# A change to a kernel

A Trainium2 kernel in raw Bass. Each change is traced through the code before it is run; then its result is given, and at the end why.

## The inputs

From the reference program:

~~~python
kernel_name = 'mk_gnn_preln_d4_gnn_r32_11d26d'
~~~

The reference program's inputs, by name, type and shape:

~~~text
x: float32 [3125, 128]
src: int32 [103125]
dst: int32 [103125]
edge_attr_32: float32 [103125, 32]
edge_weight: float32 [103125]
L0_gnn_W1: float32 [128, 288]
L0_gnn_b1: float32 [128]
L0_gnn_W2: float32 [128, 128]
L0_gnn_b2: float32 [128]
L0_gnn_Wu: float32 [128, 128]
L0_gnn_bu: float32 [128]
L0_gnn_gamma: float32 [128]
L0_gnn_beta: float32 [128]
L1_gnn_W1l: float32 [256, 128]
L1_gnn_W1r: float32 [256, 128]
L1_gnn_b1: float32 [256]
L1_gnn_W2l: float32 [48, 256]
L1_gnn_W2r: float32 [48, 256]
L1_gnn_b2: float32 [48]
L1_gnn_W3l: float32 [128, 48]
L1_gnn_W3r: float32 [128, 48]
L1_gnn_b3: float32 [128]
L2_gnn_Wl: float32 [3, 128, 128]
L2_gnn_bl: float32 [3, 128]
L2_gnn_Wr: float32 [3, 128, 128]
L3_gnn_W1: float32 [128, 128]
L3_gnn_b1: float32 [128]
L3_gnn_W2: float32 [128, 128]
L3_gnn_b2: float32 [128]
~~~

## The kernel

This version passes the check below. Parts that the changes do not touch are left out, as marked.

~~~python
from contextlib import ExitStack
import concourse.bass as bass
from concourse import mybir
F32 = mybir.dt.float32
F16 = mybir.dt.float16
BF16 = mybir.dt.bfloat16
I32 = mybir.dt.int32
ALU = mybir.AluOpType
ACT = mybir.ActivationFunctionType
AX = mybir.AxisListType
P = 128
N = 3125
E = 103125
D = 128
ED = 32
NT = (N + P - 1) // P
NPAD = NT * P
W = 16
J = (N + W - 1) // W
NCOL = J * W
CH = 5
BLK = CH * P
CP = -(-(E + BLK) // P)
CP += CP % 2
EPAD = CP * P
# ... lines 26 to 32 stand in the diff
SLABS = 3
H1, M2 = 2 * D, 48
# ... lines 35 to 103 stand in the diff
                def step(ins):
# ... lines 105 to 130 stand in the diff
                def step(ins):
# ... lines 132 to 225 stand in the diff
        adj, psum = d["adj"], d["psum"]
        rec = sb("win_rec", [P, S, CH * REC], F32)
        lhs = sb("lhs", [ED + W, 2, BLK], F32)
        rhs = sb("rhs", [ED + W, S, D], F32)
# ... lines 230 to 239 stand in the diff
        deg_win = sb("deg_win", [4, S, W], F32)
# ... lines 241 to 247 stand in the diff
        lhs_in = [new(f"lhs_in{s}") for s in range(S)]
        gathered = [new(f"gathered{s}") for s in range(S)]
        agg_stored = [new(f"agg_stored{s}") for s in range(S)]
# ... lines 251 to 253 left out
        relued, adj_out, agg_out = new("relued"), new("adj_out"), new("agg_out")
# ... lines 255 to 258 left out
        def weights_of(u):
            return psum[:, 2 + u % 2, 0:NKEY]
# ... lines 261 to 278 left out
        with nc.Block() as block:
# ... lines 280 to 311 left out
            def _(pool):
# ... lines 313 to 318 left out
                nc.gpsimd.iota(iota_lo[:, :], [[1, P]], base=0, channel_multiplier=0,
                               allow_small_or_imprecise_dtypes=True).then_inc(consts, 1)
                nc.gpsimd.iota(iota_key[:, :], [[1, NKEY]], base=0, channel_multiplier=0,
                               allow_small_or_imprecise_dtypes=True).then_inc(consts, 1)
                def gather(j, s):
                    await_count(pool, rec_in[s], uses(j, s, 16) + 16)
                    await_count(pool, sums, j - S + 1)
                    for k in range(CH):
                        at = k * REC + R_SRC
                        nc.gpsimd.indirect_dma_start(
# ... lines 329 to 334 stand in the diff
            def _(dve):
                def one_hots(j, s):
                    u = s % 2
                    row = rec[:, s, :].rearrange("p (k c) -> p k c", c=REC)
                    await_count(dve, rec_in[s], uses(j, s, 16) + 16)
                    await_count(dve, multiplied, j - 1)
# ... lines 341 to 356 stand in the diff
                                                ALU.is_equal)
# ... lines 358 to 360 left out
                    nc.vector.tensor_tensor(hot_db[:, s], lhs_d, rhs_d, ALU.is_equal).then_inc(hots, 1)
                    await_count(dve, lhs_in[s], uses(j, s, 48) + 48)
                    nc.vector.tensor_scalar(lhs[ED:ED + W, s % 2, :], dst_row[ED:ED + W, s % 2, :],
                                            dst_of[ED:ED + W, bass.ds(j, 1)], None, ALU.is_equal).then_inc(hot_t, 1)
                def add(j, s):
# ... lines 366 to 368 left out
                    nc.vector.tensor_tensor(out, psum[:, 4:6, :].rearrange("p b f -> p (b f)")[:, 0:BLK], out,
                                            ALU.add).then_inc(summed, 1)
                def step(j, s):
# ... lines 372 to 378 stand in the diff
            @block.scalar
            def _(act):
                def relu_of(j, s):
                    await_count(act, summed, j + 1)
                    nc.scalar.activation(msg[:, s], msg[:, s], ACT.Relu).then_inc(relued, 1)
                def matrix_out(j, s):
# ... lines 385 to 402 stand in the diff
                def step(j, s):
                    weigh(j, s)
                    if not isinstance(j, int) or j > 1:
                        sums_out(j - 2, before(before(s)))
                    if not isinstance(j, int) or j > 0:
                        matrix_out(j - 1, before(s))
                        relu_of(j - 1, before(s))
# ... lines 410 to 416 left out
            def _(pe):
                def multiply(j, s):
                    u = s % 2
                    await_count(pe, hots, j + 1)
                    await_count(pe, adj_out, j - 1)
                    for k in range(CH):
                        nc.tensor.matmul(counts_of(s), hot_lo[:, u, k, 0, :], hot_key[:, u, k, :],
# ... lines 424 to 432 stand in the diff
                    for k in range(CH):
# ... lines 434 to 436 left out
                    await_count(pe, agg_out, j - 1)
# ... lines 438 to 447 left out
                def step(j, s):
                    multiply(j, s)
                    if not isinstance(j, int) or j > 0:
                        sum_up(j - 1, before(s))
                with pe.If(d["crowded"]["PE"] < 1):
                    pe.wait_ge(w_in, 16 * S)
                    by_window(pe, step)
# ... lines 455 to 461 stand in the diff
        def sem(name):
            return new("any_" + name)
        psum = d["psum"]
        rec = sb("rec", [P, CH * REC], F32)
        lhs = sb("lhs", [ED + W, BLK], F32)
        rhs = sb("rhs", [ED + W, D], F32)
        dst_row = sb("dst_row", [ED + W, BLK], F32)
# ... lines 469 to 474 stand in the diff
        hot_key = sb("hot_key", [P, CH, NKEY], BF16)
        matrix = sb("matrix", [P, 2, NKEY], F32)
        agg_win = sb("agg_win", [P, W], F32)
        deg_win = sb("deg_win", [4, W], F32)
# ... lines 479 to 481 left out
        iota_lo = sb("iota_lo", [P, P], BF16)
        iota_key = sb("iota_key", [P, NKEY], F16)
        consts, w_in, loaded, gathered = sem("consts"), sem("w_in"), sem("loaded"), sem("gathered")
        hots, multiplied, relued, sums = sem("hots"), sem("multiplied"), sem("relued"), sem("sums")
        rec_in, p_stored = sem("rec_in"), sem("p_stored")
        block_done, cleared, stored, out_free = sem("block_done"), sem("cleared"), sem("stored"), sem("out_free")
        dve_step, pace = sem("dve_step"), sem("pace")
# ... lines 489 to 491 left out
        with nc.Block() as block:
            @block.sync
            def _(sp):
                with sp.If(d["crowded"]["SP"] >= 1):
# ... lines 496 to 498 left out
                    with sp.Fori(0, J) as j:
# ... lines 500 to 514 left out
                        sp.dma_start(d["agg"][:, bass.ds(j * W, W)], agg_win[:, :]).then_inc(stored, 16)
                        sp.dma_start(d["deg"][:, bass.ds(j * W, W)], deg_win[:, :]).then_inc(stored, 16)
                        await_count(sp, stored, (j + 1) * 64)
                        sp.sem_inc(out_free, 1)
            @block.gpsimd
            def _(pool):
                with pool.If(d["crowded"]["Pool"] >= 1):
                    for out, pattern, base, rows in (
                            (key0, [[NKEY, J]], 0, 0), (dst_of, [[W, J]], -ED, 1), (iota_d, [[NT, W]], 0, 0),
# ... lines 524 to 529 stand in the diff
                        await_count(pool, rec_in, (r + 1) * 16)
                        for k in range(CH):
                            at = k * REC + R_SRC
# ... lines 533 to 540 left out
                    pool.sem_inc(block_done, 1)
            @block.vector
            def _(dve):
                def block_of(j, n):
                    steps = [0]
                    def link(ins):
                        steps[0] += 1
                        ins.then_inc(dve_step, 1)
# ... lines 549 to 561 stand in the diff
                                                 ALU.subtract))
# ... lines 563 to 569 left out
                    dve.sem_inc(hots, 1)
# ... lines 571 to 583 left out
                    nc.vector.tensor_tensor(agg_win[:, :], agg_win[:, :], psum[:, 6, 0:W], ALU.add)
                    nc.vector.tensor_tensor(deg_win[:, :], deg_win[:, :], psum[0:4, 7, 0:W], ALU.add)
# ... lines 586 to 592 stand in the diff
                            nc.vector.memset(out, 0.0).then_inc(cleared, 1)
                        await_count(dve, cleared, (j + 1) * 3)
                        with dve.Fori(0, R) as r:
                            block_of(j, j * R + r)
            @block.tensor
            def _(pe):
                with pe.If(d["crowded"]["PE"] >= 1):
                    with pe.Fori(0, J) as j:
                        with pe.Fori(0, R) as r:
# ... lines 602 to 617 left out
                            await_count(pe, relued, n + 1)
# ... lines 619 to 622 left out
def counts_slab(d):
    return d["adj"][:, :, :].rearrange("p t n -> p (t n)").bitcast(F32)[:, 0:SLABS * WG * NKEY].rearrange(
# ... lines 625 to 642 stand in the diff
        self.stats = sb(name + "_stats", [P, GT, 6], F32)
        self.mv = sb(name + "_mv", [P, GT, 2], F32)
        self.std = sb(name + "_std", [P, GT], F32)
        self.varied, self.rooted = new(name + "_varied"), new(name + "_rooted")
# ... lines 647 to 660 left out
    def on_scalar(self, act, eps, c):
        n = len(tiles_of(c))
        act.wait_ge(self.varied, c + 1)
        self.nc.scalar.activation(self.std[:, 0:n], self.mv[:, 0:n, 1], ACT.Sqrt,
                                  bias=eps[:, 0:1]).then_inc(self.rooted, 1)
def schedule(lag=1):
    steps = [("sum", 0)]
    for c in range(1, G - 1):
        steps += [("sum", c), ("tail", c - 1)]
# ... lines 670 to 675 stand in the diff
        self.rows = 2 * width if width == M2 else width
        self.taken = [(0, 2 * width), (2 * width, 2 * width)] if width == M2 else [(q * width, width)
                                                                               for q in range(number)]
    def clear(self, nc, pool, cleared):
        nc.gpsimd.memset(self.of(3, slice(0, NT)), 0.0).then_inc(cleared, 1)
# ... lines 681 to 683 left out
class Split:
    def __init__(self, nc, new, name, v, parts, squares=None, trash=None):
        self.nc, self.v, self.parts, self.squares, self.trash = nc, v, parts, squares, trash
        self.given, self.relued, self.hi = new(name + "_given"), new(name + "_relued"), new(name + "_hi")
        self.rest, self.mid, self.done = new(name + "_rest"), new(name + "_mid"), new(name + "_cut")
        self.squared = new(name + "_squared")
    def on_scalar(self, act, c):
# ... lines 691 to 704 stand in the diff
            self.nc.scalar.copy(self.parts.of(1, tiles), v).then_inc(self.mid, 1)
# ... lines 706 to 721 left out
        def sb(name, shape, dt):
            return ctx.enter_context(nc.sbuf_tensor(name, shape, dt))
        psum, ident, ones = d["psum"], d["ident"], d["ones"]
# ... lines 725 to 729 left out
        h0 = sb("h0_in", [P, GT, D], F32)
# ... lines 731 to 738 left out
        w_in, deg_in, cleared = new("t_w_in"), new("t_deg_in"), new("t_cleared")
# ... lines 740 to 742 left out
        y_ready, x_ready, x_stored, normed = new("t_y"), new("t_x"), new("t_x_stored"), new("t_normed")
# ... lines 744 to 853 left out
class Layer:
    def __init__(self, nc, new, d, name, ctx, parts):
        self.nc, self.d, self.name, self.ctx, self.parts = nc, d, name, ctx, parts
        self.new = lambda n: new(name + "_" + n)
        self.psum, self.ident, self.ones = d["psum"], d["ident"], d["ones"]
        self.aggT = self.sb("aggT", [P, 2, GT * P], F32)
        self.hT = self.sb("hT", [P, 2, GT * P], F32)
        self.summed, self.agg_sb, self.agg_read = self.new("summed"), self.new("agg_sb"), self.new("agg_read")
        self.ht_psum, self.ht_sb = self.new("ht_psum"), self.new("ht_sb")
        self.w_in, self.counts_in, self.h_copied = self.new("w_in"), self.new("counts_in"), self.new("h_copied")
        self.dve_sem, self.u_psum, self.combined = self.new("dve"), self.new("u_psum"), self.new("combined")
    def sb(self, name, shape, dt):
        return self.ctx.enter_context(self.nc.sbuf_tensor(self.name + "_" + name, shape, dt))
# ... lines 867 to 877 left out
        m, rows = min(WG, J - c * WG), self.parts.rows
# ... lines 879 to 885 left out
        copy = h_copy(self.d)
# ... lines 887 to 900 left out
        nc, adj, parts = self.nc, self.d["adj"], self.parts
# ... lines 902 to 920 left out
    def copy_sums(self, act, c):
        n, rows = min(GT * P, NCOL - c * GT * P), self.parts.rows
# ... lines 923 to 929 stand in the diff
        n, rows = len(tiles_of(c)) * P, self.parts.rows
# ... lines 931 to 937 stand in the diff
    bank = banks[c % len(banks)]
    for i, t in enumerate(tiles_of(c)):
        for q, (at, width) in enumerate(parts.taken):
            last = nc.tensor.matmul(d["psum"][0:width, bank, i * P:(i + 1) * P], parts.tiles[:, t, at:at + width],
                                    d["ident_b"][:, :], start=(q == 0), stop=(q == len(parts.taken) - 1))
    last.then_inc(ht_psum, 1)
# ... lines 944 to 946 left out
        psum = L.psum
# ... lines 948 to 951 left out
        h1, b1, v, z = d["h1"], d["b1_wide"], d["y_group"], d["z"]
        out = d["h_out"]
        relued, t_psum, t_sb, yz_psum = L.new("relued"), L.new("t_psum"), L.new("t_sb"), L.new("yz_psum")
        given, hi, rest, mid, done = L.new("given"), L.new("hi"), L.new("rest"), L.new("mid"), L.new("cut")
# ... lines 956 to 1087 left out
        psum, z = L.psum, d["z"]
# ... lines 1089 to 1139 left out
        psum, rows = L.psum, 2 * M2
# ... lines 1141 to 1144 left out
        x_in, x_ready, x_stored, normed = L.new("x_in"), L.new("x_ready"), L.new("x_stored"), L.new("normed")
# ... lines 1146 to 1221 left out
        psum = L.psum
# ... lines 1223 to 1230 left out
        x_in, x_ready, x_stored, normed = L.new("x_in"), L.new("x_ready"), L.new("x_stored"), L.new("normed")
# ... lines 1232 to 1321 left out
def weighted_layers(nc, new, d):
    SL = SLABS
    with ExitStack() as ctx:
        def sb(name, shape, dt):
            return ctx.enter_context(nc.sbuf_tensor("wl_" + name, shape, dt))
        def sem(name):
            return new("wl_" + name)
        psum, ident = d["psum"], d["ident"]
# ... lines 1330 to 1335 left out
        b = [sb("b1", [P, D], F32), free_a[:, 2 * GT * D:2 * GT * D + D]]
        hT = free_b[:, 0:GT * P]
        aggT = free_b[:, GT * P:3 * GT * P].rearrange("p (a n) -> p a n", a=2)
        def hT_of(m):
            return aggT[:, m % 2] if m < G else hT
# ... lines 1341 to 1349 left out
        w_in, slab_in = sem("w_in"), [sem(f"slab_in{i}") for i in range(SL)]
        ht_psum, ht_sb, p_psum, scaled = sem("ht_psum"), sem("ht_sb"), sem("p_psum"), sem("scaled")
        summed, agg_sb, t_psum, combined, relued = (sem("summed"), sem("agg_sb"), sem("t_psum"), sem("combined"),
                                                    sem("relued"))
        x_in, x_ready, stored = sem("x_in"), sem("x_ready"), sem("stored")
        dve_sem = sem("dve")
        with nc.Block() as block:
# ... lines 1357 to 1444 left out
            def _(act):
                def copy_t(m):
                    n = len(tiles_of(m % G)) * P
                    act.wait_ge(ht_psum, m + 1)
                    if m > G:
# ... lines 1450 to 1456 stand in the diff
                    act.wait_ge(summed, n + 1)
                    if n >= 2:
                        act.wait_ge(t_psum, n - 1)
                    nc.scalar.copy(aggT[:, n % 2, 0:m], psum[:, 0, 0:m]).then_inc(agg_sb, 1)
# ... lines 1461 to 1535 left out
        def new(name):
            held.append(nc.alloc_semaphore(name=name))
            return held[-1]
# ... lines 1539 to 1545 left out
        d["psum"] = ctx.enter_context(nc.psum_tensor("psum", [P, 8, 512], F32))
# ... lines 1547 to 1597 left out
        for layer, which, out in flow:
# ... lines 1599 to 1641 left out
~~~

## The check

Each version is built for the chip and then run in the instruction-level simulator with its race detector on. The run must end, and the outputs must be finite and agree with the reference within bounds. A version can fail by a data race, a semaphore race, a deadlock, NaN or inf, wrong values, a read of memory that it has not written, or a refusal by the build. The simulator fills memory that was never written with NaN and refuses most reads of bytes that still belong to an earlier tile.

## Change 1, to the kernel above

~~~diff
--- before.py
+++ after.py
@@ -26,7 +26,9 @@
 NKEY = W * NT
 FAR = 4000
 REC = 8
-R_KEY, R_D25, R_LO, R_W1, R_W2, R_W3, R_ONE, R_SRC = range(REC)
+R_KEY, R_D25, R_LO, R_W1, R_W2, R_W, R_UNUSED, R_SRC = range(REC)
+UP = 2048.0
+W_MOST = 30.0
 GT = 4
 G = (NT + GT - 1) // GT
 WG = GT * P // W
@@ -35,69 +37,99 @@
 UNROLL = 7
 LN_EPS = 1e-5
 L2_EPS = 1e-12
+def tiles_of(c):
+    return range(c * GT, min((c + 1) * GT, NT))
+def linker(eng, sem):
+    count = [0]
+    def link(ins):
+        count[0] += 1
+        ins.then_inc(sem, 1)
+        eng.wait_ge(sem, count[0])
+    return link
+def group_ap(dram, c):
+    t0, t1 = tiles_of(c)[0], tiles_of(c)[-1] + 1
+    return dram[t0 * P:t1 * P, :].rearrange("(t p) f -> p t f", p=P)
 def prepare(nc, new, d):
     with ExitStack() as ctx:
         def sb(name, shape, dt):
             return ctx.enter_context(nc.sbuf_tensor(name, shape, dt))
+        psum, ident, ones = d["psum"], d["ident"], d["ones"]
         dst_i = sb("dst_i", [P, CP], I32)
         nxt_i = sb("nxt_i", [P, CP], I32)
         src_i = sb("src_i", [P, CP], I32)
         hi_i = sb("hi_i", [P, CP], I32)
         lo_i = sb("lo_i", [P, CP], I32)
-        win = sb("win", [P, CP], F16)
-        win_next = sb("win_next", [P, CP], F16)
-        junk = sb("junk", [P, 2, CP], F16)
+        bad = sb("bad", [P, CP], F16)
         w_sb = sb("w_sb", [P, CP], F32)
-        w_rest = sb("w_rest", [P, CP], F32)
-        w_hi = sb("w_hi", [P, CP], BF16)
-        w_mid = sb("w_mid", [P, CP], BF16)
+        w_up = sb("w_up", [P, CP], F32)
+        hi_f = sb("hi_f", [P, CP], F32)
+        w_hi = sb("w_hi", [P, CP], F16)
+        w_lo = sb("w_lo", [P, CP], F16)
         dst_f = sb("dst_f", [P, CP], F32)
         rec = sb("rec", [P, CP, REC], F32)
-        counts = sb("counts", [P, J + 2], F32)
-        thresholds = sb("thresholds", [P, J + 1], F32)
-        ones = sb("prep_ones", [P, P], F32)
-        starts_f = sb("starts_f", [1, J + 2], F32)
+        first = sb("first", [P, 2 * P], F32)
+        first_col = sb("first_col", [P, 2], F32)
+        before = sb("before", [P, 2 * P], F32)
+        row_of = sb("row_of", [P, 2], F32)
+        row_i = sb("row_i", [P, 2], I32)
+        dst_rows = sb("search_rows", [P, 2, CP], I32)
+        lower = sb("lower", [P, 2, CP], F16)
+        within = sb("within", [P, 2], F32)
+        start_col = sb("start_col", [P, 2], F32)
+        bad_sum = sb("bad_sum", [P, 1], F32)
+        starts_f = sb("starts_f", [1, 2 * P + 1], F32)
         over = sb("over", [1, J], F32)
+        over_sum = sb("over_sum", [1, 2], F32)
         x = sb("x_all", [P, NT, D], F32)
         h = sb("h0_all", [P, NT, D], F32)
-        pq = sb("pq", [P, 2, NT, D], F32)
-        hT = sb("hT", [P, 2, P], F32)
+        pq = sb("pq", [P, NT, 2, D], F32)
+        hT = sb("prep_hT", [P, 2, GT * P], F32)
         w_ab = sb("w_ab", [D, 2 * D], F32)
         b1 = sb("b1_row", [1, D], F32)
         stats = sb("stats", [P, NT, 6], F32)
         mv = sb("mv", [P, NT, 2], F32)
         std = sb("std", [P, NT], F32)
         rstd = sb("rstd", [P, NT], F32)
-        eps = sb("prep_eps", [P, 1], F32)
-        edges_in, x_in, w_in = new("edges_in"), new("x_in"), new("wab_in")
-        shifted, counted = new("shifted"), new("counted")
-        recs, pool_step = new("recs_built"), new("pool_step")
-        consts = new("prep_consts")
-        started, start_row, over_row = new("starts_psum"), new("start_row"), new("over_row")
+        dst_in, edges_in, w_in = new("dst_in"), new("edges_in"), new("wab_in")
+        x_in = [new(f"x_in{c}") for c in range(G)]
+        shifted, recs, pool_step, dve_step = new("shifted"), new("recs_built"), new("pool_step"), new("prep_dve")
+        firsts, begun, rows_psum, rows_ready, rows_in = (new("firsts"), new("begun"), new("rows_psum"),
+                                                         new("rows_ready"), new("rows_in"))
+        start_cols, starts_psum = new("start_cols"), new("starts_psum")
         varied, stded, normed, h_ready = new("varied"), new("stded"), new("normed"), new("h_ready")
         ht_psum, ht_sb, pq_psum, pq_sb = new("ht_psum"), new("ht_sb"), new("pq_psum"), new("pq_sb")
         stored = new("prep_stored")
-        compared = new("windows_compared")
-        dve_step = new("prep_dve_step")
+        def normalise(dve, step, c):
+            t0, t1 = tiles_of(c)[0], tiles_of(c)[-1] + 1
+            dve.wait_ge(stded, c + 1)
+            step(nc.vector.reciprocal(rstd[:, t0:t1], std[:, t0:t1]))
+            for t in tiles_of(c):
+                last = nc.vector.tensor_scalar(h[:, t, :], x[:, t, :], mv[:, t, 0:1], rstd[:, t:t + 1],
+                                               ALU.subtract, ALU.mult)
+            last.then_inc(normed, 1)
         with nc.Block() as block:
             @block.sync
             def _(sp):
-                for dst, src in ((dst_i, d["dst"][0:EPAD]), (nxt_i, d["dst"][1:EPAD + 1]),
-                                 (src_i, d["src"][0:EPAD]), (w_sb, d["w"][0:EPAD])):
+                for dst, src in ((dst_i, d["dst"][0:EPAD]), (nxt_i, d["dst"][1:EPAD + 1])):
+                    sp.dma_start(dst[:, :], src.rearrange("(p c) -> p c", p=P)).then_inc(dst_in, 16)
+                for c in range(G):
+                    t = slice(tiles_of(c)[0], tiles_of(c)[-1] + 1)
+                    sp.dma_start(x[:, t], group_ap(d["x"], c)).then_inc(x_in[c], 16)
+                for dst, src in ((src_i, d["src"][0:EPAD]), (w_sb, d["w"][0:EPAD])):
                     sp.dma_start(dst[:, :], src.rearrange("(p c) -> p c", p=P)).then_inc(edges_in, 16)
-                sp.dma_start(x[:, :, :], d["x"].rearrange("(t p) f -> p t f", p=P)).then_inc(x_in, 16)
                 sp.dma_start(w_ab[:, 0:D], d["L0_W1"][0:D, :]).then_inc(w_in, 16)
                 sp.dma_start(w_ab[:, D:2 * D], d["L0_W1"][D:2 * D, :]).then_inc(w_in, 16)
                 sp.dma_start(b1[:, :], d["L0_b1"].rearrange("(a f) -> a f", a=1)).then_inc(w_in, 16)
+                for c in range(G):
+                    t = slice(tiles_of(c)[0], tiles_of(c)[-1] + 1)
+                    sp.wait_ge(pq_sb, c + 1)
+                    sp.dma_start(group_ap(d["h0"], c), h[:, t]).then_inc(stored, 16)
+                    sp.dma_start(group_ap(d["P"], c), pq[:, t, 0]).then_inc(stored, 16)
+                    sp.dma_start(group_ap(d["Q"], c), pq[:, t, 1]).then_inc(stored, 16)
                 sp.wait_ge(recs, 1)
                 sp.dma_start(d["records"].rearrange("(p c) k -> p c k", p=P), rec[:, :, :]).then_inc(stored, 16)
                 sp.dma_start(d["dst_row"].rearrange("(p c) -> p c", p=P), dst_f[:, :]).then_inc(stored, 16)
-                sp.wait_ge(h_ready, NT)
-                sp.dma_start(d["h0"].rearrange("(t p) f -> p t f", p=P), h[:, :, :]).then_inc(stored, 16)
-                sp.wait_ge(pq_sb, NT)
-                sp.dma_start(d["P"].rearrange("(t p) f -> p t f", p=P), pq[:, 0]).then_inc(stored, 16)
-                sp.dma_start(d["Q"].rearrange("(t p) f -> p t f", p=P), pq[:, 1]).then_inc(stored, 16)
-                sp.wait_ge(stored, 80)
+                sp.wait_ge(stored, 16 * (3 * G + 2))
             @block.gpsimd
             def _(pool):
                 steps = [0]
@@ -105,26 +137,25 @@
                     steps[0] += 1
                     ins.then_inc(pool_step, 1)
                     pool.wait_ge(pool_step, steps[0])
-                nc.gpsimd.memset(ones[:, :], 1.0).then_inc(consts, 1)
-                nc.gpsimd.memset(eps[:, :], LN_EPS).then_inc(consts, 1)
-                nc.gpsimd.iota(thresholds[:, :], [[1, J + 1]], base=0, channel_multiplier=0,
-                               allow_small_or_imprecise_dtypes=True).then_inc(consts, 1)
-                nc.gpsimd.memset(rec[:, :, R_ONE], 1.0)
-                pool.wait_ge(edges_in, 64)
-                nc.gpsimd.tensor_copy(rec[:, :, R_SRC].bitcast(I32), src_i[:, :])
+                nc.gpsimd.iota(first[:, :], [[W, 2 * P]], base=0, channel_multiplier=0,
+                               allow_small_or_imprecise_dtypes=True).then_inc(firsts, 1)
+                nc.gpsimd.iota(first_col[:, :], [[W * P, 2]], base=0, channel_multiplier=W,
+                               allow_small_or_imprecise_dtypes=True).then_inc(firsts, 1)
+                pool.wait_ge(rows_ready, 1)
+                for half in range(2):
+                    nc.gpsimd.indirect_dma_start(
+                        dst_rows[:, half, :], None, d["dst"][0:EPAD].rearrange("(p c) -> p c", p=P),
+                        bass.IndirectOffsetOnAxis(ap=row_i[:, half:half + 1], axis=0)).then_inc(rows_in, 16)
                 step(nc.gpsimd.tensor_copy(dst_f[:, :], dst_i[:, :]))
                 step(nc.gpsimd.tensor_scalar(rec[:, :, R_D25], dst_f[:, :], float(NT), None, ALU.mult))
-                step(nc.gpsimd.tensor_copy(w_hi[:, :], w_sb[:, :]))
-                nc.gpsimd.tensor_copy(rec[:, :, R_W1], w_hi[:, :])
-                step(nc.gpsimd.tensor_tensor(w_rest[:, :], w_sb[:, :], w_hi[:, :], ALU.subtract))
-                step(nc.gpsimd.tensor_copy(w_mid[:, :], w_rest[:, :]))
-                nc.gpsimd.tensor_copy(rec[:, :, R_W2], w_mid[:, :])
-                step(nc.gpsimd.tensor_tensor(rec[:, :, R_W3], w_rest[:, :], w_mid[:, :], ALU.subtract))
+                pool.wait_ge(edges_in, 32)
+                nc.gpsimd.tensor_copy(rec[:, :, R_SRC].bitcast(I32), src_i[:, :])
                 pool.wait_ge(shifted, 1)
                 nc.gpsimd.tensor_copy(rec[:, :, R_LO], lo_i[:, :])
-                step(nc.gpsimd.tensor_copy(w_rest[:, :], hi_i[:, :]))
-                step(nc.gpsimd.tensor_tensor(rec[:, :, R_KEY], rec[:, :, R_D25], w_rest[:, :], ALU.add))
+                step(nc.gpsimd.tensor_copy(hi_f[:, :], hi_i[:, :]))
+                step(nc.gpsimd.tensor_tensor(rec[:, :, R_KEY], rec[:, :, R_D25], hi_f[:, :], ALU.add))
                 pool.drain().then_inc(recs, 1)
+                pool.wait_ge(rows_in, 32)
             @block.vector
             def _(dve):
                 steps = [0]
@@ -132,94 +163,112 @@
                     steps[0] += 1
                     ins.then_inc(dve_step, 1)
                     dve.wait_ge(dve_step, steps[0])
-                dve.wait_ge(x_in, 16)
-                for t in range(NT):
-                    last = nc.vector.bn_stats(stats[:, t, :], x[:, t, :])
-                step(last)
-                for t in range(NT):
-                    last = nc.vector.bn_aggr(mv[:, t, :], stats[:, t, :])
-                last.then_inc(varied, 1)
-                dve.wait_ge(edges_in, 64)
+                dve.wait_ge(firsts, 2)
+                dve.wait_ge(dst_in, 32)
+                nc.vector.tensor_copy(bad_sum[:, :], dst_i[:, 0:1]).then_inc(dve_step, 1)
+                steps[0] += 1
+                dve.wait_ge(dve_step, steps[0])
+                nc.vector.tensor_scalar(before[:, :], first[:, :], bad_sum[:, 0:1], None, ALU.is_gt).then_inc(begun, 1)
+                dve.wait_ge(rows_psum, 1)
+                step(nc.vector.tensor_scalar(row_of[:, :], psum[:, 7, 0:2], 1.0, 0.0, ALU.subtract, ALU.max))
+                nc.vector.tensor_copy(row_i[:, :], row_of[:, :]).then_inc(rows_ready, 1)
+                for c in range(G):
+                    dve.wait_ge(x_in[c], 16)
+                    for t in tiles_of(c):
+                        last = nc.vector.bn_stats(stats[:, t, :], x[:, t, :])
+                    step(last)
+                    for t in tiles_of(c):
+                        last = nc.vector.bn_aggr(mv[:, t, :], stats[:, t, :])
+                    last.then_inc(varied, 1)
+                    if c >= 1:
+                        normalise(dve, step, c - 1)
+                normalise(dve, step, G - 1)
+                dve.wait_ge(edges_in, 32)
                 nc.vector.tensor_scalar(lo_i[:, :], src_i[:, :], P - 1, None, ALU.bitwise_and)
                 step(nc.vector.tensor_scalar(hi_i[:, :], src_i[:, :], 7, None, ALU.logical_shift_right))
                 dve.sem_inc(shifted, 1)
-                dve.wait_ge(stded, 1)
-                step(nc.vector.reciprocal(rstd[:, :], std[:, :]))
-                for t in range(NT):
-                    nc.vector.tensor_scalar(h[:, t, :], x[:, t, :], mv[:, t, 0:1], rstd[:, t:t + 1],
-                                            ALU.subtract, ALU.mult).then_inc(normed, 1)
-                dve.wait_ge(pool_step, 1)
-                step(nc.vector.tensor_scalar(dst_i[:, :], dst_i[:, :], 4, None, ALU.logical_shift_right))
-                nc.vector.tensor_copy(win[:, :], dst_i[:, :])
-                step(nc.vector.tensor_scalar(nxt_i[:, :], nxt_i[:, :], 4, None, ALU.logical_shift_right))
-                step(nc.vector.tensor_copy(win_next[:, :], nxt_i[:, :]))
-                step(nc.vector.tensor_tensor(junk[:, 0], win_next[:, :], win[:, :], ALU.is_lt))
-                step(nc.vector.reduce_sum(counts[:, J + 1:J + 2], junk[:, 0], axis=AX.X))
-                dve.wait_ge(consts, 3)
-                dve.sem_inc(compared, 2)
-                with dve.Fori(0, J // 14) as i:
-                    for k in range(14):
-                        dve.wait_ge(compared, i * 14 + (k + 1))
-                        nc.vector.tensor_scalar(junk[:, k % 2], win[:, :], thresholds[:, bass.ds(i * 14 + k, 1)], 0.0,
-                                                       ALU.is_lt, ALU.add, accum_out=counts[:, bass.ds(i * 14 + k, 1)]
-                                                       ).then_inc(compared, 1)
-                dve.wait_ge(compared, J + 2)
-                step(nc.vector.tensor_scalar(junk[:, 0], win[:, :], float(J), 0.0, ALU.is_lt, ALU.add,
-                                        accum_out=counts[:, J:J + 1]))
-                dve.drain().then_inc(counted, 1)
-                dve.wait_ge(started, 1)
-                step(nc.vector.tensor_copy(starts_f[:, :], d["psum"][0:1, 7, 0:J + 2]))
+                nc.vector.tensor_copy(rec[:, :, R_W], w_sb[:, :])
+                nc.vector.memset(rec[:, :, R_UNUSED], 0.0)
+                step(nc.vector.tensor_scalar(w_up[:, :], w_sb[:, :], UP, None, ALU.mult))
+                step(nc.vector.tensor_copy(w_hi[:, :], w_up[:, :]))
+                nc.vector.tensor_copy(rec[:, :, R_W1], w_hi[:, :])
+                step(nc.vector.tensor_tensor(w_lo[:, :], w_up[:, :], w_hi[:, :], ALU.subtract))
+                nc.vector.tensor_copy(rec[:, :, R_W2], w_lo[:, :])
+                step(nc.vector.tensor_tensor(bad[:, :], nxt_i[:, :], dst_i[:, :], ALU.is_lt))
+                step(nc.vector.scalar_tensor_tensor(out=bad[:, :], in0=w_sb[:, :], scalar=W_MOST, in1=bad[:, :],
+                                                    op0=ALU.is_gt, op1=ALU.add))
+                step(nc.vector.scalar_tensor_tensor(out=bad[:, :], in0=w_sb[:, :], scalar=-W_MOST, in1=bad[:, :],
+                                                    op0=ALU.is_lt, op1=ALU.add))
+                step(nc.vector.reduce_sum(bad_sum[:, :], bad[:, :], axis=AX.X))
+                dve.wait_ge(rows_in, 32)
+                for half in range(2):
+                    last = nc.vector.tensor_scalar(lower[:, half], dst_rows[:, half], first_col[:, half:half + 1], 0.0,
+                                                   ALU.is_lt, ALU.add, accum_out=within[:, half:half + 1])
+                step(last)
+                nc.vector.scalar_tensor_tensor(out=start_col[:, :], in0=row_of[:, :], scalar=float(CP),
+                                               in1=within[:, :], op0=ALU.mult, op1=ALU.add).then_inc(start_cols, 1)
+                dve.wait_ge(starts_psum, 1)
+                step(nc.vector.tensor_copy(starts_f[:, :], psum[0:1, 6, 0:2 * P + 1]))
                 nc.vector.tensor_copy(d["starts"][0:1, 0:J + 1], starts_f[:, 0:J + 1])
                 step(nc.vector.tensor_tensor(over[:, :], starts_f[:, 1:J + 1], starts_f[:, 0:J], ALU.subtract))
                 step(nc.vector.tensor_scalar(over[:, :], over[:, :], float(BLK), None, ALU.is_gt))
-                step(nc.vector.reduce_sum(starts_f[:, 0:1], over[:, :], axis=AX.X))
-                step(nc.vector.tensor_tensor(starts_f[:, 1:2], starts_f[:, 0:1], starts_f[:, J + 1:J + 2], ALU.add))
-                step(nc.vector.tensor_copy(d["starts"][0:1, J + 1:J + 2], starts_f[:, 1:2]))
-            def copy_pq(act, t):
-                act.wait_ge(pq_psum, t + 1)
-                nc.scalar.copy(pq[:, :, t, :], d["psum"][:, 2 + t % 2, 0:2 * D].rearrange("p (a f) -> p a f", a=2)
-                               ).then_inc(pq_sb, 1)
+                step(nc.vector.reduce_sum(over_sum[:, 0:1], over[:, :], axis=AX.X))
+                step(nc.vector.tensor_tensor(over_sum[:, 1:2], over_sum[:, 0:1], starts_f[:, 2 * P:2 * P + 1], ALU.add))
+                step(nc.vector.tensor_copy(d["starts"][0:1, J + 1:J + 2], over_sum[:, 1:2]))
             @block.scalar
             def _(act):
-                act.wait_ge(consts, 3)
-                act.wait_ge(varied, 1)
-                nc.scalar.activation(std[:, :], mv[:, :, 1], ACT.Sqrt, bias=eps[:, 0:1]).then_inc(stded, 1)
-                for t in range(NT):
-                    act.wait_ge(normed, t + 1)
-                    nc.scalar.activation(h[:, t, :], h[:, t, :], ACT.Relu).then_inc(h_ready, 1)
-                    if t >= 1:
-                        copy_pq(act, t - 1)
-                    act.wait_ge(ht_psum, t + 1)
-                    if t >= 2:
-                        act.wait_ge(pq_psum, t - 1)
-                    nc.scalar.copy(hT[:, t % 2, :], d["psum"][:, t % 2, 0:P]).then_inc(ht_sb, 1)
-                copy_pq(act, NT - 1)
+                def copy_pq(c):
+                    t0, n = tiles_of(c)[0], len(tiles_of(c))
+                    act.wait_ge(pq_psum, c + 1)
+                    nc.scalar.copy(pq[:, t0:t0 + n].rearrange("p t a f -> p (t a f)"), psum[:, 2 + 2 * (c % 2):4 + 2 * (
+                        c % 2), :].rearrange("p b f -> p (b f)")[:, 0:n * 2 * D]).then_inc(pq_sb, 1)
+                for c in range(G):
+                    t0, n = tiles_of(c)[0], len(tiles_of(c))
+                    act.wait_ge(varied, c + 1)
+                    nc.scalar.activation(std[:, t0:t0 + n], mv[:, t0:t0 + n, 1], ACT.Sqrt,
+                                         bias=d["eps"][:, 0:1]).then_inc(stded, 1)
+                    if c >= 1:
+                        copy_pq(c - 1)
+                    act.wait_ge(normed, c + 1)
+                    nc.scalar.activation(h[:, t0:t0 + n], h[:, t0:t0 + n], ACT.Relu).then_inc(h_ready, 1)
+                    act.wait_ge(ht_psum, c + 1)
+                    if c >= 2:
+                        act.wait_ge(pq_psum, c - 1)
+                    nc.scalar.copy(hT[:, c % 2, 0:n * P], psum[:, c % 2, 0:n * P]).then_inc(ht_sb, 1)
+                copy_pq(G - 1)
             @block.tensor
             def _(pe):
-                psum, ident = d["psum"], d["ident"]
+                def rows_of_windows():
+                    pe.wait_ge(begun, 1)
+                    for half in range(2):
+                        last = nc.tensor.matmul(psum[:, 7, half:half + 1], before[:, half * P:(half + 1) * P],
+                                                ones[:, 0:1], start=True, stop=True)
+                    last.then_inc(rows_psum, 1)
+                rows_of_windows()
                 pe.wait_ge(w_in, 48)
-                pe.wait_ge(consts, 3)
-                for t in range(NT + 1):
-                    if t < NT:
-                        pe.wait_ge(h_ready, t + 1)
-                        if t >= 2:
-                            pe.wait_ge(ht_sb, t - 1)
-                        nc.tensor.transpose(psum[:, t % 2, 0:P], h[:, t, :], ident[:, :]).then_inc(ht_psum, 1)
-                    if t >= 1:
-                        u = t - 1
-                        pe.wait_ge(ht_sb, u + 1)
-                        if u >= 2:
-                            pe.wait_ge(pq_sb, u - 1)
-                        out = psum[:, 2 + u % 2, 0:2 * D]
-                        nc.tensor.matmul(out, hT[:, u % 2, :], w_ab[:, :], start=True, stop=False)
-                        nc.tensor.matmul(out[:, D:2 * D], ones[0:1, :], b1[:, :], start=False,
-                                         stop=True).then_inc(pq_psum, 1)
-                pe.wait_ge(counted, 1)
-                nc.tensor.matmul(psum[0:1, 7, 0:J + 2], ones[:, 0:1], counts[:, :], start=True,
-                                 stop=True).then_inc(started, 1)
+                for c in range(G):
+                    pe.wait_ge(h_ready, c + 1)
+                    if c >= 2:
+                        pe.wait_ge(ht_sb, c - 1)
+                    for i, t in enumerate(tiles_of(c)):
+                        last = nc.tensor.transpose(psum[:, c % 2, i * P:(i + 1) * P], h[:, t, :], ident[:, :])
+                    last.then_inc(ht_psum, 1)
+                    pe.wait_ge(ht_sb, c + 1)
+                    if c >= 2:
+                        pe.wait_ge(pq_sb, c - 1)
+                    for i in range(len(tiles_of(c))):
+                        out = psum[:, 2 + 2 * (c % 2) + i // 2, (i % 2) * 2 * D:(i % 2 + 1) * 2 * D]
+                        nc.tensor.matmul(out, hT[:, c % 2, i * P:(i + 1) * P], w_ab[:, :], start=True, stop=False)
+                        last = nc.tensor.matmul(out[:, D:2 * D], ones[0:1, :], b1[:, :], start=False, stop=True)
+                    last.then_inc(pq_psum, 1)
+                pe.wait_ge(start_cols, 1)
+                for half in range(2):
+                    nc.tensor.matmul(psum[0:1, 6, half * P:(half + 1) * P], start_col[:, half:half + 1], ident[:, :],
+                                     start=True, stop=True)
+                nc.tensor.matmul(psum[0:1, 6, 2 * P:2 * P + 1], ones[:, 0:1], bad_sum[:, :], start=True,
+                                 stop=True).then_inc(starts_psum, 1)
 def edge_pass(nc, new, d):
     S = 4
-    CH_ACT = 4
     with ExitStack() as ctx:
         def sb(name, shape, dt):
             return ctx.enter_context(nc.sbuf_tensor(name, shape, dt))
@@ -230,10 +279,10 @@
         dst_row = sb("dst_rows", [ED + W, 2, BLK], F32)
         msg = sb("msg", [P, S, CH, D], F32)
         key = sb("key", [P, S, CH, 2], F32)
-        wts = sb("wts", [P, S, CH, 4], BF16)
+        wts = sb("wts", [P, S, CH, 4], F16)
         hot_d = sb("hot_d", [P, S, CH, W], F32)
         hot_db = sb("hot_db", [P, S, CH, W], BF16)
-        hot_lo = sb("hot_lo", [P, 2, CH, 4, P], BF16)
+        hot_lo = sb("hot_lo", [P, 2, CH, 3, P], F16)
         hot_key = sb("hot_key", [P, 2, CH, NKEY], BF16)
         aw_out = sb("aw_out", [P, S, NKEY], F32)
         agg_win = sb("agg_win", [P, S, W], F32)
@@ -241,7 +290,7 @@
         key0 = sb("key0", [P, J], F32)
         dst_of = sb("dst_of", [P, J], F32)
         iota_d = sb("iota_d", [P, W], F32)
-        iota_lo = sb("iota_lo", [P, P], BF16)
+        iota_lo = sb("iota_lo", [P, P], F16)
         iota_key = sb("iota_key", [P, NKEY], F16)
         consts, w_in = new("edge_consts"), new("w1c_in")
         rec_in = [new(f"rec_in{s}") for s in range(S)]
@@ -329,6 +378,8 @@
                             msg[:, s, k, :], None, d["P"],
                             bass.IndirectOffsetOnAxis(ap=rec[:, s, at:at + 1].bitcast(I32), axis=0)
                         ).then_inc(gathered[s], 16)
+                nc.gpsimd.memset(wts[:, :, :, 2:3], 0.0).then_inc(consts, 1)
+                nc.gpsimd.memset(wts[:, :, :, 3:4], UP).then_inc(consts, 1)
                 with pool.If(d["crowded"]["Pool"] < 1):
                     by_window(pool, gather)
             @block.vector
@@ -341,16 +392,11 @@
                     await_count(dve, sums, j - S + 1)
                     nc.vector.tensor_scalar(key[:, s], row[:, :, 0:2], key0[:, bass.ds(j, 1)], None,
                                             ALU.subtract).then_inc(keyed, 1)
-                    nc.vector.tensor_copy(wts[:, s], row[:, :, R_W1:R_ONE + 1])
+                    nc.vector.tensor_copy(wts[:, s, :, 0:2], row[:, :, R_W1:R_W2 + 1])
                     for k in range(CH):
                         lo = row[:, k, R_LO:R_LO + 1]
                         last = nc.vector.tensor_scalar(hot_lo[:, u, k, 0, :], iota_lo[:, :], lo, None, ALU.is_equal)
                     last.then_inc(hot_los, 1)
-                    for k in range(CH_ACT, CH):
-                        lo = row[:, k, R_LO:R_LO + 1]
-                        for q in range(3):
-                            nc.vector.tensor_scalar(hot_lo[:, u, k, 1 + q, :], iota_lo[:, :], lo,
-                                                    row[:, k, R_W1 + q:R_W1 + q + 1], ALU.is_equal, ALU.mult)
                     await_count(dve, keyed, j + 1)
                     for k in range(CH):
                         nc.vector.tensor_scalar(hot_key[:, u, k, :], iota_key[:, :], key[:, s, k, 0:1], None,
@@ -372,7 +418,7 @@
                     one_hots(j, s)
                     if not isinstance(j, int) or j > 0:
                         add(j - 1, before(s))
-                dve.wait_ge(consts, 5)
+                dve.wait_ge(consts, 7)
                 with dve.If(d["crowded"]["DVE"] < 1):
                     by_window(dve, step)
                     add(J - 1, S - 1)
@@ -385,18 +431,20 @@
                     await_count(act, multiplied, j + 1)
                     await_count(act, aw_stored[s], uses(j, s, 16))
                     nc.scalar.copy(adj[:, :, bass.ds(j * W, W)], counts_of(s).rearrange("p (w t) -> p t w", t=NT))
-                    nc.scalar.copy(aw_out[:, s, :].rearrange("p (t w) -> p t w", w=W),
-                                   weights_of(s).rearrange("p (w t) -> p t w", t=NT)).then_inc(adj_out, 1)
+                    nc.scalar.activation(aw_out[:, s, :].rearrange("p (t w) -> p t w", w=W),
+                                         weights_of(s).rearrange("p (w t) -> p t w", t=NT), ACT.Copy,
+                                         scale=1 / UP).then_inc(adj_out, 1)
                 def sums_out(j, s):
                     await_count(act, sums, j + 1)
                     await_count(act, agg_stored[s], uses(j, s, 32))
                     nc.scalar.copy(agg_win[:, s, :], psum[:, 6 + s % 2, 0:W])
-                    nc.scalar.copy(deg_win[:, s, :], psum[0:4, 6 + s % 2, 32:32 + W]).then_inc(agg_out, 1)
+                    nc.scalar.activation(deg_win[:, s, :], psum[0:4, 6 + s % 2, 32:32 + W], ACT.Copy,
+                                         scale=1 / UP).then_inc(agg_out, 1)
                 def weigh(j, s):
                     row = rec[:, s, :].rearrange("p (k c) -> p k c", c=REC)
                     await_count(act, hot_los, j + 1)
-                    for k in range(CH_ACT):
-                        for q in range(3):
+                    for k in range(CH):
+                        for q in range(2):
                             last = nc.scalar.activation(hot_lo[:, s % 2, k, 1 + q, :], hot_lo[:, s % 2, k, 0, :],
                                                         ACT.Copy, scale=row[:, k, R_W1 + q:R_W1 + q + 1])
                     last.then_inc(weighted, 1)
@@ -424,9 +472,9 @@
                                          start=(k == 0), stop=(k == CH - 1))
                     await_count(pe, weighted, j + 1)
                     for k in range(CH):
-                        for q in range(3):
+                        for q in range(2):
                             last = nc.tensor.matmul(weights_of(s), hot_lo[:, u, k, 1 + q, :], hot_key[:, u, k, :],
-                                                    start=(k == 0 and q == 0), stop=(k == CH - 1 and q == 2))
+                                                    start=(k == 0 and q == 0), stop=(k == CH - 1 and q == 1))
                     last.then_inc(multiplied, 1)
                     await_count(pe, hot_t, j + 1)
                     await_count(pe, summed, j)
@@ -455,7 +503,7 @@
                     sum_up(J - 1, S - 1)
 def crowded_edge_pass(nc, new, d):
     R = -(-E // BLK)
-    STEPS = 6
+    STEPS = 10
     with ExitStack() as ctx:
         def sb(name, shape, dt):
             return ctx.enter_context(nc.sbuf_tensor("any_" + name, shape, dt))
@@ -469,6 +517,7 @@
         msg = sb("msg", [P, CH, D], F32)
         key = sb("key", [P, CH, 2], F32)
         wts = sb("wts", [P, CH, 4], BF16)
+        w3 = sb("w3", [P, 3, CH], F32)
         hot_d = sb("hot_d", [P, CH, W], F32)
         hot_db = sb("hot_db", [P, CH, W], BF16)
         hot_lo = sb("hot_lo", [P, CH, 4, P], BF16)
@@ -524,6 +573,7 @@
                             (iota_lo, [[1, P]], 0, 0), (iota_key, [[1, NKEY]], 0, 0)):
                         nc.gpsimd.iota(out[:, :], pattern, base=base, channel_multiplier=rows,
                                        allow_small_or_imprecise_dtypes=True).then_inc(consts, 1)
+                    nc.gpsimd.memset(wts[:, :, 3:4], 1.0).then_inc(consts, 1)
                     with pool.Fori(0, R) as r:
                         pool.dma_start(rec[:, :], d["records"][bass.ds(r * BLK, BLK), :].rearrange(
                             "(p k) c -> p (k c)", p=P)).then_inc(rec_in, 16)
@@ -549,13 +599,20 @@
                         await_count(dve, dve_step, n * STEPS + steps[0])
                     row = rec[:, :].rearrange("p (k c) -> p k c", c=REC)
                     await_count(dve, loaded, (n + 1) * 80)
-                    nc.vector.tensor_copy(wts[:, :], row[:, :, R_W1:R_ONE + 1])
+                    w, rest = row[:, :, R_W], w3[:, 2]
+                    link(nc.vector.tensor_copy(wts[:, :, 0], w))
+                    nc.vector.tensor_copy(w3[:, 0], wts[:, :, 0])
+                    link(nc.vector.tensor_tensor(rest, w, wts[:, :, 0], ALU.subtract))
+                    link(nc.vector.tensor_copy(wts[:, :, 1], rest))
+                    nc.vector.tensor_copy(w3[:, 1], wts[:, :, 1])
+                    link(nc.vector.tensor_tensor(rest, rest, wts[:, :, 1], ALU.subtract))
+                    nc.vector.tensor_copy(wts[:, :, 2], rest)
                     for k in range(CH):
                         lo = row[:, k, R_LO:R_LO + 1]
                         nc.vector.tensor_scalar(hot_lo[:, k, 0, :], iota_lo[:, :], lo, None, ALU.is_equal)
                         for q in range(3):
                             nc.vector.tensor_scalar(hot_lo[:, k, 1 + q, :], iota_lo[:, :], lo,
-                                                    row[:, k, R_W1 + q:R_W1 + q + 1], ALU.is_equal, ALU.mult)
+                                                    w3[:, q, k:k + 1], ALU.is_equal, ALU.mult)
                     nc.vector.tensor_scalar(lhs[ED:ED + W, :], dst_row[ED:ED + W, :], dst_of[ED:ED + W, bass.ds(j, 1)],
                                             None, ALU.is_equal)
                     link(nc.vector.tensor_scalar(key[:, :], row[:, :, 0:2], key0[:, bass.ds(j, 1)], None,
@@ -586,7 +643,7 @@
                     dve.drain().then_inc(block_done, 1)
                     await_count(dve, block_done, n + 2)
                 with dve.If(d["crowded"]["DVE"] >= 1):
-                    dve.wait_ge(consts, 5)
+                    dve.wait_ge(consts, 6)
                     with dve.Fori(0, J) as j:
                         await_count(dve, out_free, j + 1)
                         for out in (matrix[:, :], agg_win[:, :], deg_win[:, :]):
@@ -625,18 +682,6 @@
         "p (s j k) -> p s j k", s=SLABS, k=NKEY)
 def h_copy(d):
     return counts_slab(d)[:, SLABS - 1].rearrange("p j k -> p (j k)")[:, 0:NT * D].rearrange("p (t f) -> p t f", f=D)
-def tiles_of(c):
-    return range(c * GT, min((c + 1) * GT, NT))
-def linker(eng, sem):
-    count = [0]
-    def link(ins):
-        count[0] += 1
-        ins.then_inc(sem, 1)
-        eng.wait_ge(sem, count[0])
-    return link
-def group_ap(dram, c):
-    t0, t1 = tiles_of(c)[0], tiles_of(c)[-1] + 1
-    return dram[t0 * P:t1 * P, :].rearrange("(t p) f -> p t f", p=P)
 class Norm:
     def __init__(self, nc, new, sb, name):
         self.nc = nc
@@ -670,6 +715,7 @@
     return steps + [("tail", G - 2), ("sum", G - 1)] + [("tail", c) for c in range(G - 1, G - 1 + lag)]
 class Parts:
     def __init__(self, buffer, dt, width, number):
+        self.up = UP if dt == F16 else 1.0
         self.width, self.number, self.block = width, number, width * (4 if width == M2 else number)
         self.flat = (buffer[:, :] if dt == F16 else buffer[:, :].bitcast(BF16))[:, 0:NT * self.block]
         self.tiles = self.flat.rearrange("p (t f) -> p t f", f=self.block)
@@ -691,14 +737,14 @@
         n, tiles = len(tiles_of(c)), slice(tiles_of(c)[0], tiles_of(c)[-1] + 1)
         v = self.v[:, 0:n, 0:self.parts.width]
         act.wait_ge(self.given, c + 1)
-        self.nc.scalar.activation(v, v, ACT.Relu).then_inc(self.relued, 1)
+        self.nc.scalar.activation(v, v, ACT.Relu, scale=self.parts.up).then_inc(self.relued, 1)
         act.wait_ge(self.relued, c + 1)
         self.nc.scalar.copy(self.parts.of(0, tiles), v).then_inc(self.hi, 1)
         if self.squares is not None:
             for i, t in enumerate(tiles_of(c)):
                 if t:
                     act.wait_ge(self.squared, t)
-                self.nc.scalar.activation(self.trash[:, :], v[:, i, :], ACT.Square,
+                self.nc.scalar.activation(self.trash[:, :], v[:, i, :], ACT.Square, scale=1 / self.parts.up,
                                           accum_out=self.squares[:, t:t + 1]).then_inc(self.squared, 1)
         if self.parts.number == 3:
             act.wait_ge(self.rest, c + 1)
@@ -923,7 +969,8 @@
         act.wait_ge(self.summed, c + 1)
         if c >= 2:
             act.wait_ge(self.agg_read, c - 1)
-        self.nc.scalar.copy(self.aggT[0:rows, c % 2, 0:n], self.psum[0:rows, 0, 0:n]).then_inc(self.agg_sb, 1)
+        self.nc.scalar.activation(self.aggT[0:rows, c % 2, 0:n], self.psum[0:rows, 0, 0:n], ACT.Copy,
+                                  scale=1 / self.parts.up).then_inc(self.agg_sb, 1)
     def transpose_h(self, pe, c):
         transpose_parts(self.nc, self.d, self.parts, pe, c, self.ht_psum, self.ht_sb)
     def copy_ht(self, act, c):
@@ -931,7 +978,8 @@
         act.wait_ge(self.ht_psum, c + 1)
         if c >= 2:
             act.wait_ge(self.u_psum, c - 1)
-        self.nc.scalar.copy(self.hT[0:rows, c % 2, 0:n], self.psum[0:rows, 1, 0:n]).then_inc(self.ht_sb, 1)
+        self.nc.scalar.activation(self.hT[0:rows, c % 2, 0:n], self.psum[0:rows, 1, 0:n], ACT.Copy,
+                                  scale=1 / self.parts.up).then_inc(self.ht_sb, 1)
 def transpose_parts(nc, d, parts, pe, c, ht_psum, ht_sb, banks=(1,)):
     if c >= len(banks):
         pe.wait_ge(ht_sb, c + 1 - len(banks))
@@ -1450,7 +1498,8 @@
                         act.wait_ge(p_psum, m)
                     elif m >= 2:
                         act.wait_ge(p_psum, m - 1)
-                    nc.scalar.copy(hT_of(m)[:, 0:n], psum[:, 4 if m < G and m % 2 else 1, 0:n]).then_inc(ht_sb, 1)
+                    nc.scalar.activation(hT_of(m)[:, 0:n], psum[:, 4 if m < G and m % 2 else 1, 0:n], ACT.Copy,
+                                         scale=1 / d["h_in"].up if m < G else 1.0).then_inc(ht_sb, 1)
                 def copy_sums(n):
                     c = order[n]
                     m = min(GT * P, NCOL - c * GT * P)
~~~

### Trace

1. Hunks in order.
 - Constants: record slots become R_W1, R_W2, R_W, R_UNUSED; `UP` and `W_MOST` are added.
 - Helpers move above `prepare`.
 - `prepare` buffers: `bad`, `w_up`, `hi_f`, `w_hi`, `w_lo`, `first`, `before`, `row_of`, `row_i`, `dst_rows`, `lower`, `within`, `start_col` and others; `pq` becomes [P, NT, 2, D]; `x_in` is one semaphore per group.
 - sync: loads reordered; per-group stores of h0, P and Q; then the record store.
 - gpsimd: iotas, two indirect DMAs, part of `rec`, then `recs`.
 - vector: a row search through PSUM bank 7, normalisation by group, the weight parts of `rec`, start counts through bank 6.
 - scalar and tensor: per group, banks 0 to 5.
 - `edge_pass`: F16 `wts` and `hot_lo`, three planes, `consts` 7, scales by 1/UP.
 - `crowded_edge_pass`: `w3`, `STEPS` 10, `consts` 6.
 - `Parts`, `Split`, `Layer`, `weighted_layers`: scales by `up`.

2. Slots. `range(REC)` still gives eight names, with R_KEY 0, R_D25 1, R_LO 2, R_W1 3, R_W2 4, R_W 5, R_UNUSED 6, R_SRC 7. In `edge_pass`, `row[:, :, R_W1:R_W2 + 1]` is two columns into `wts[:, s, :, 0:2]`, which matches.

3. Search arithmetic. N = 3125 gives NT = 25, J = 196; CP = 811 rounded up to 812. `before[p, w]` is 1 where 16w exceeds the first dst of row p. The two matmuls sum over p, so `psum[:, 7, half]` holds, for window half*128 + partition, the number of rows begun before it. Subtracting 1 and clamping at 0 gives the row. `start_col` is row*812 plus the count within the row, which is the start index. 257 columns of bank 6 fit within 512, and J + 1 = 197 of them are used. The arithmetic holds.

4. Does Pool read `dst_i` before it lands? Its old `edges_in` wait of 64 is gone from in front of `tensor_copy(dst_f[:, :], dst_i[:, :])`. Pool does wait for `rows_ready` 1. Vector increments that after `dve.wait_ge(dst_in, 32)`, and two DMAs of 16 make exactly 32. The order is transitive, so this read is covered.

5. Is `bad_sum` reused too early? It first holds `dst_i[:, 0:1]` and is read to make `before`. Vector then waits `rows_psum`, which PE increments only after `begun`. The later `reduce_sum` is stepped before `start_cols`, on which PE waits before reading `bad_sum`. This is ordered.

6. Groups: G = 7, with the last holding one tile. For c = 0, vector increments `varied` to 1; scalar writes `std` and sets `stded` to 1; vector runs `normalise` for 0 only after the statistics of group 1. Scalar waits for `normed` 1, then PE transposes into bank 0 and multiplies into banks 2 and 3. At c = 2, PE waits `ht_sb` 1 and `pq_sb` 1 before reusing those banks. Scalar reaches `copy_pq(1)` after `stded` 3. At c = 6, `normalise(dve, step, G - 1)` supplies `normed` 7. No cyclic wait appears.

7. Who writes `rec`, and who orders those writes before the store? Pool writes R_SRC, R_D25, R_LO and R_KEY. R_W, R_UNUSED, R_W1 and R_W2 are now vector writes, for example `nc.vector.tensor_copy(rec[:, :, R_W], w_sb[:, :])` and `nc.vector.tensor_copy(rec[:, :, R_W2], w_lo[:, :])`. In the passing version Pool wrote every slot, so its drain covered the whole buffer.

8. The reader is `sp.dma_start(d["records"]..., rec[:, :, :])` after `sp.wait_ge(recs, 1)`. The only increment is `pool.drain().then_inc(recs, 1)`, and a Pool drain says nothing of vector work. Pool's last wait on vector before it is `pool.wait_ge(shifted, 1)`. Vector issues `dve.sem_inc(shifted, 1)` before its first `rec` write. So `recs` can reach 1 with none of the four vector slots written.

9. Might another wait on sync cover it? Sync first waits `pq_sb` up to 7. That depends on `normed` 7, which vector incremented in `normalise(..., G - 1)`, also before the `rec` writes. The final `pq_psum` is incremented before PE reaches `start_cols`, so PE's later wait adds nothing. `dve_step` is waited on only by vector. Pool's `rows_in` wait stands after the drain and counts DMAs. No path runs from the vector writes to the DMA read.

10. Timing may favour either side. After `shifted`, vector runs several operations over 812 columns, while Pool needs three copies or adds and a drain; sync also waits for the last group's transposes, products and copy. Even if the writes land first, the overlap remains unordered for a detector that follows semaphores. If the read comes first, `rec` holds never-written bytes.

11. Edge pass counts: two added `memset(...).then_inc(consts, 1)` raise 5 to 7, as awaited. The weight planes are all made on scalar now, each `weigh` loop covering CH = 5, and PE waits `weighted`. F16 against BF16 operands appears in `hot_lo` with `hot_key`; the Trainium skill does not say whether that mix is legal.

12. Crowded pass: four `link` calls are added, 6 + 4 = 10, which matches `STEPS`. One memset makes `consts` 6. `w3` is read by the one-hots with no separate wait after the last `tensor_copy(w3[:, 1], ...)`, but the following linked subtraction on the same in-order queue closes after it.

13. Space: `prepare` grows by about 11 KiB (`dst_rows` 6,496, `lower` 3,248, `w_up` and `hi_f` 6,496, against `win`, `junk` and others removed). The total cannot be formed, since the persistent buffers are left out.

14. Forecast: the fault met on every schedule is the unordered pair of step 8, vector writes of `rec` against the sync DMA's read of it, because `shifted` is raised too early and `recs` carries only Pool's progress. A never-written read is the same fault on one schedule only. The race detector should report a data race first.

Verdict before the run: it fails with a data race (chance of passing: 5 in 100).

### Result

The version failed with a data race.

~~~text
RaceCondition: Single-core race (core 0)
READ(rec) without proper synchronization with prior op WRITE(rec) which is DVE instruction #89, but this READ is only synchronized with DVE instructions through #88. The current op is SDMA packets on HWDGE queue of SP (qSPDynamicHW) engines 0,1,2,3,4,5,6,7,8,9,10,11,12,13,14,15 (#35 on engine 0).
Prior Instruction I-272 : DVE TensorCopy out=[dt.float32@rec_set+5:[[6496, 128], [8, 812]]] in=[dt.float32@w_sb_set:[[812, 128], [1, 812]]] 
Current Instruction I-118 :  SP DMACopy wait:S[recs_built]>=1 out=[dt.float32@dram_records_set:[[6496, 128], [1, 6496]]] in=[dt.float32@rec_set:[[6496, 128], [1, 6496]]] queue=qSPDynamicHW mode=Copy oob_is_err=True cce_op=AluOpType.bypass single_packet=False ant_dge_precooked=True  update:S[prep_stored]+=16
~~~

## Trying a fix

Step 8 found this: DVE #89, I-272, is the `R_W` copy at `rec_set+5`; I-118 is the record store behind `recs_built>=1`, ordered only through DVE #88. `recs` must also count vector's completion after `R_W2`, its last `rec` write, and sync must await both.

~~~diff
--- before.py
+++ after.py
@@ -127,5 +127,5 @@
                     sp.dma_start(group_ap(d["P"], c), pq[:, t, 0]).then_inc(stored, 16)
                     sp.dma_start(group_ap(d["Q"], c), pq[:, t, 1]).then_inc(stored, 16)
-                sp.wait_ge(recs, 1)
+                sp.wait_ge(recs, 2)
                 sp.dma_start(d["records"].rearrange("(p c) k -> p c k", p=P), rec[:, :, :]).then_inc(stored, 16)
                 sp.dma_start(d["dst_row"].rearrange("(p c) -> p c", p=P), dst_f[:, :]).then_inc(stored, 16)
@@ -195,4 +195,5 @@
                 step(nc.vector.tensor_tensor(w_lo[:, :], w_up[:, :], w_hi[:, :], ALU.subtract))
                 nc.vector.tensor_copy(rec[:, :, R_W2], w_lo[:, :])
+                dve.drain().then_inc(recs, 1)
                 step(nc.vector.tensor_tensor(bad[:, :], nxt_i[:, :], dst_i[:, :], ALU.is_lt))
                 step(nc.vector.scalar_tensor_tensor(out=bad[:, :], in0=w_sb[:, :], scalar=W_MOST, in1=bad[:, :],
~~~

The vector drain follows all four vector slots, the Pool drain follows the other four, and a count of 2 needs both, so the store reads a finished `rec`. Nothing on vector before its drain waits for the store, so no cycle appears. `dve_step` counts and buffer sizes stay as they were. The remaining risk is a second fault in the later passes, which this race hid, above all in the scaling whose lines are partly left out. Chance of passing: 83 in 100.

The patched version passed the check.

The run confirms that no race on `rec` remains in this check; the patched version was not run on a chip. The patch cures the fault, since a count of 2 needs both engines' drains. It keeps the whole change. Given up is only that the sync store may start before Vector's writes end, and that Vector's later `bad` operations may start before its drain ends. No other printed place needs the same mend.

## Why change 1 failed

In the passing kernel `sp.wait_ge(recs, 1)` sufficed because Pool wrote every slot before its drain. The rule comes from the message and the code: the writes of each engine need a path of waits to a reader that another engine issues, direct or through a further engine. The Trainium skill, in "Trainium Architecture — The Big Picture", calls unsynchronised access to the same memory a real hazard between independent engines, so a chip could store unfinished records; not run.

The trace in hindsight. The trace's forecast was right. Steps 7 to 9 decided it: they list the four slots moved to Vector, show that `shifted` is raised before the first of those writes, and rule out `pq_sb`, `dve_step` and `rows_in` as other paths. One count in step 3 is short: besides the 197 start columns of bank 6, column 256, the `bad_sum` total, is used in `over_sum`, so 198 are used; the outcome does not depend on it. Recounted: CP is 812, Pool has three operations after `shifted`, `STEPS` is 6 + 4 = 10, and the buffers of `prepare` grow by 11,432 bytes per partition, about 11 KiB. The patched version passes, so the F16 with BF16 operands of step 11 and the space of step 13 cause no failure in this check. The total in step 13 rested on left-out lines.

To carry over. When a change moves some writes of a buffer to another engine, check that the reading DMA also waits, directly or through an engine that itself waited, for that engine's last write to complete; a drain on the old engine alone covers only that engine's own work.
